# A change to a kernel

A Trainium2 kernel in raw Bass. Each change is traced through the code before it is run; then its result is given, and at the end why.

## The inputs

From the reference program:

~~~python
kernel_name = 'mk_adj_preln_d2_adj_r2_a414c7'
~~~

The reference program's inputs, by name, type and shape:

~~~text
x: float32 [32, 256, 384]
adj: float32 [32, 256, 256]
L0_gnn_W_left: float32 [2, 384, 384]
L0_gnn_W_right: float32 [2, 384, 384]
L0_gnn_W_lin: float32 [2, 384, 384]
L0_gnn_b_lin: float32 [2, 384]
L0_gnn_ln_a: float32 [2, 384]
L0_gnn_ln_b: float32 [2, 384]
L1_gnn_Wq: float32 [384, 384]
L1_gnn_Wk: float32 [384, 384]
L1_gnn_Wv: float32 [384, 384]
L1_gnn_bv: float32 [384]
L1_gnn_Wo: float32 [384, 384]
L1_gnn_bo: float32 [384]
~~~

## The kernel

This version passes the check below. Parts that the changes do not touch are left out, as marked.

~~~python
from contextlib import ExitStack
import concourse.bass as bass
from concourse import mybir
F32 = mybir.dt.float32
F32R = mybir.dt.float32r
ALU = mybir.AluOpType
ACT = mybir.ActivationFunctionType
AX = mybir.AxisListType
P = 128
GRAPHS, NODES, H = 32, 256, 384
LAYERS, HEADS = 2, 12
D = H // HEADS
KC = H // P
NB = NODES // P
HPC = P // D
PAIRS = HEADS * NB // 2
PPC = PAIRS // KC
EPS_PRE = 1e-5
EPS_STD = 1e-3
EPS_SUM = 1e-10
BIG = 3.4e38
TILE = {"T": 0, "G": NB, "H": NB + KC, "U": 2 * NB + KC, "X": 3 * NB + KC}
LAYER_TILES = 4 * NB + KC
SPLITS = NB + KC
PROJ = {("CT", 0): 0, ("CT", 1): 1, ("QK", 0): 2, ("QK", 1): 3, ("V", 0): 4, ("V", 1): 5, ("QK", 2): 6}
PROJ_SPLIT = {("CT", 0): 0, ("CT", 1): 1, ("QK", 0): 2, ("QK", 1): 3, ("QK", 2): 4}
OUT = {("O", 0): 0, ("O", 1): 1, ("O", 2): 2, ("Y", 0): 3, ("Y", 1): 4}
GNN_W = ["left0", "right0", "lin0", "left1", "right1", "lin1"]
WEIGHTS = GNN_W + ["q", "k", "v", "o"]
FIRST_WEIGHTS = 2
PROB_BUFS = 3
VECTORS = 8
SPREAD_DMAS = P // D
TENSOR_ORDER = (
    (2, "H", 1, 0), (3, "P", 1), (3, "P", 2), (2, "H", 1, 1), (3, "S", 6), (3, "P", 3), (2, "U", 1, 0),
    (2, "U", 1, 1), (3, "S", 7), (3, "O", 0), (3, "P", 4), (3, "P", 5), (3, "S", 8), (3, "S", 9), (2, "X", 1, 0),
    (2, "X", 1, 1), (1, "G", 0, 0), (3, "P", 6), (1, "G", 0, 1), (1, "G", 0, 2), (3, "P", 7), (1, "H", 0, 0),
    (1, "H", 0, 1), (1, "U", 0, 0), (2, "CT", 0), (2, "CT", 1), (1, "U", 0, 1), (3, "S", 10), (2, "QK", 0),
    (3, "O", 1), (3, "S", 11), (3, "P", 8), (1, "X", 0, 0), (1, "X", 0, 1), (3, "P", 9), (2, "QK", 1), (3, "P", 10),
    (3, "P", 11), (1, "T", 1, 0), (2, "V", 0), (3, "O", 2), (2, "S", 0), (2, "S", 1), (2, "V", 1), (1, "T", 1, 1),
    (3, "Y", 0), (3, "Y", 1), (0, "T", 0, 0), (2, "S", 2), (2, "P", 0), (1, "G", 1, 0), (2, "S", 3), (1, "G", 1, 1),
    (1, "G", 1, 2), (2, "S", 4), (0, "T", 0, 1), (2, "S", 5), (2, "QK", 2),
)
SCALAR_ORDER = (
    (3, "SC", 3), (3, "QK", 2), (3, "EX", 4), (3, "P", 1), (3, "P", 2), (3, "EX", 5), (3, "P", 3), (3, "SC", 4),
    (3, "SC", 5), (2, "E", 1, 0), (1, "T", 0, 0), (2, "E", 1, 1), (1, "T", 0, 1), (3, "EX", 6), (3, "P", 4),
    (3, "P", 5), (3, "EX", 7), (3, "SC", 6), (1, "G", 0, 0), (3, "EX", 8), (3, "O", 0), (3, "SC", 7), (3, "EX", 9),
    (1, "G", 0, 1), (3, "P", 6), (3, "P", 7), (1, "G", 0, 2), (2, "CT", 0), (2, "CT", 1), (1, "E", 0, 0),
    (3, "SC", 8), (1, "E", 0, 1), (2, "QK", 0), (3, "EX", 10), (3, "O", 1), (3, "P", 8), (3, "SC", 9),
    (3, "EX", 11), (3, "SC", 10), (3, "P", 9), (3, "SC", 11), (3, "P", 10), (3, "P", 11), (1, "T", 1, 0),
    (2, "QK", 1), (3, "O", 2), (2, "EX", 0), (1, "T", 1, 1), (2, "SC", 0), (2, "EX", 1), (2, "EX", 2),
    (1, "G", 1, 0), (2, "P", 0), (2, "EX", 3), (1, "G", 1, 1), (2, "SC", 1), (1, "G", 1, 2), (2, "SC", 2),
)
VECTOR_ORDER = (
    (3, "R", 3), (3, "S", 5), (3, "A", 4), (2, "G", 1, 2), (3, "A", 5), (3, "QK", 2), (0, "LNXa"), (3, "R", 4),
    (2, "H", 1, 0), (2, "H", 1, 1), (3, "S", 6), (3, "R", 5), (3, "A", 6), (2, "U", 1, 0), (2, "U", 1, 1),
    (3, "S", 7), (1, "T", 0, 0), (3, "A", 7), (3, "R", 6), (3, "S", 8), (1, "T", 0, 1), (2, "X", 1, 0), (3, "R", 7),
    (3, "S", 9), (2, "X", 1, 1), (2, "N", 1, 0), (1, "G", 0, 0), (2, "N", 1, 1), (1, "G", 0, 1), (2, "CLa"),
    (3, "O", 0), (1, "G", 0, 2), (2, "CNORM"), (1, "H", 0, 0), (1, "H", 0, 1), (1, "U", 0, 0), (2, "CT", 0),
    (2, "CT", 1), (3, "A", 8), (3, "R", 8), (1, "U", 0, 1), (3, "S", 10), (3, "A", 9), (3, "A", 10), (3, "R", 9),
    (2, "QK", 0), (3, "S", 11), (3, "A", 11), (3, "R", 10), (1, "X", 0, 0), (3, "R", 11), (1, "X", 0, 1),
    (1, "N", 0, 0), (1, "N", 0, 1), (1, "T", 1, 0), (2, "QK", 1), (2, "S", 0), (3, "O", 1), (3, "O", 2),
    (0, "LNXb"), (2, "S", 1), (2, "A", 0), (3, "Y", 0), (2, "R", 0), (2, "V", 0), (1, "T", 1, 1), (2, "A", 1),
    (2, "V", 1), (2, "R", 1), (2, "S", 2), (2, "A", 2), (2, "S", 3), (1, "G", 1, 0), (3, "Y", 1), (1, "G", 1, 1),
    (2, "A", 3), (2, "R", 2), (2, "S", 4),
)
GPSIMD_ORDER = (
    (2, "E", 1, 0), (2, "E", 1, 1), (3, "ACC"), (2, "X", 1, 0), (2, "X", 1, 1), (1, "MASK"), (2, "CLp"),
    (0, "LNXp"), (1, "E", 0, 0), (1, "E", 0, 1), (1, "X", 0, 0), (1, "X", 0, 1),
)
SYNC_ORDER = (
    (0, "ldx"), (3, "stack", 2), (4, "store"), (2, "ldres"), (1, "ldat"), (2, "stack", 0), (2, "ldac"), (0, "ldan"),
    (2, "stack", 1),
)
BANK = {
    ("G", 0, 0): 0, ("QK", 0): 0, ("S", 0): 0, ("T", 0, 0): 0, ("T", 1, 0): 0, ("G", 0, 2): 1, ("G", 1, 2): 1,
    ("O", 1): 1, ("P", 2): 1, ("S", 2): 1, ("S", 3): 1, ("U", 1, 1): 1, ("X", 1, 0): 1, ("Y", 0): 1, ("G", 1, 0): 2,
    ("O", 0): 2, ("S", 6): 2, ("U", 0, 1): 2, ("V", 0): 2, ("X", 0, 0): 2, ("CT", 1): 3, ("G", 0, 1): 3,
    ("P", 1): 3, ("P", 3): 3, ("P", 5): 3, ("QK", 1): 3, ("S", 11): 3, ("S", 4): 3, ("T", 1, 1): 3, ("H", 0, 0): 4,
    ("H", 1, 0): 4, ("O", 2): 4, ("P", 10): 4, ("S", 7): 4, ("S", 9): 4, ("Y", 1): 4, ("CT", 0): 5, ("G", 1, 1): 5,
    ("H", 1, 1): 5, ("P", 11): 5, ("P", 4): 5, ("P", 7): 5, ("S", 10): 5, ("S", 5): 5, ("X", 1, 1): 5, ("P", 6): 6,
    ("P", 8): 6, ("P", 9): 6, ("QK", 2): 6, ("S", 8): 6, ("U", 0, 0): 6, ("U", 1, 0): 6, ("V", 1): 6,
    ("H", 0, 1): 7, ("P", 0): 7, ("S", 1): 7, ("T", 0, 1): 7, ("X", 0, 1): 7,
}
BEHIND = max(s[0] for order in (TENSOR_ORDER, SCALAR_ORDER, VECTOR_ORDER, GPSIMD_ORDER, SYNC_ORDER) for s in order)
def steps_of(order, n):
    for behind, *step in order:
        g = n - behind
        if not isinstance(g, int) or 0 <= g < GRAPHS:
            yield g, tuple(step)
def tenant_before(n, at):
    bank = BANK[TENSOR_ORDER[at][1:]]
    for _ in range(2 * len(TENSOR_ORDER)):
        at -= 1
        if at < 0:
            at, n = len(TENSOR_ORDER) - 1, n - 1
        behind, *step = TENSOR_ORDER[at]
        g = n - behind
        if BANK[tuple(step)] == bank and (not isinstance(g, int) or 0 <= g < GRAPHS):
            return g, tuple(step)
    return None
def build(nc, x, adj, adj_t, w, vec, out):
    ctx = ExitStack()
    with ctx:
        def sb(name, shape, dt=F32):
            return ctx.enter_context(nc.sbuf_tensor(name, shape, dt))
        passed = ctx.enter_context(nc.semaphore("passed"))
        class Count:
            def __init__(self, name, per, unit=1):
                self.sem = ctx.enter_context(nc.semaphore(name))
                self.per, self.unit = per, unit
            def at(self, g, k):
                return g * (self.per * self.unit) + k * self.unit
            def due(self, g, k):
                value = self.at(g, k)
                return not isinstance(value, int) or value > 0
# ... lines 117 to 125 left out
        x_in = sb("x_in", [P, NB, H])
        adj_n = sb("adj_n", [P, NB, NODES])
        adj_tr = sb("adj_tr", [P, NB, NODES])
# ... lines 129 to 136 left out
        x1 = sb("x1", [P, NB, H])
# ... lines 138 to 146 left out
        adj_c = sb("adj_c", [P, NB, NODES])
# ... lines 148 to 152 left out
        acc = sb("acc", [P, NB, H])
# ... lines 154 to 168 left out
        banks = [ctx.enter_context(nc.psum_tensor(f"ps_bank{i}", [P, 512], F32)) for i in range(8)]
        vec_loaded = ctx.enter_context(nc.semaphore("vec_loaded"))
        pieces = [(k, c) for k in WEIGHTS for c in range(KC)]
        stages = [prob_t[:, :, :, :].rearrange("p a b c -> p (a b c)")[:, i * H:(i + 1) * H] for i in range(5)]
        piece_loaded = [ctx.enter_context(nc.semaphore(f"piece_loaded{i}")) for i in range(len(stages))]
        piece_hi = ctx.enter_context(nc.semaphore("piece_hi"))
        piece_lo = ctx.enter_context(nc.semaphore("piece_lo"))
        consts = ctx.enter_context(nc.semaphore("consts"))
        x_loaded = Count("x_loaded", 1, 16)
        xres_loaded = Count("xres_loaded", 1, 16)
        adjn_loaded = Count("adjn_loaded", 1, 16)
        adjt_loaded = Count("adjt_loaded", 1, 16)
        adjc_loaded = Count("adjc_loaded", 1, 16)
        out_stored = Count("out_stored", 1, 16)
# ... lines 183 to 185 left out
        def by_layer(name, per):
            return [Count(f"{name}{l}", per) for l in range(LAYERS)]
        mask_ready = Count("mask_ready", 1)
        gnn_full = by_layer("gnn_full", LAYER_TILES)
# ... lines 190 to 193 left out
        att_ready = by_layer("att_ready", NB)
# ... lines 195 to 200 left out
        h_next = by_layer("h_next", NB)
        c_chain = Count("c_chain", 5)
        c_rstd_ready = Count("c_rstd_ready", 1)
        c_normed = Count("c_normed", NB)
        acc_ready = Count("acc_ready", NB)
        proj_full = Count("proj_full", len(PROJ))
        proj_free = Count("proj_free", len(PROJ))
        out_full = Count("out_full", len(OUT))
        out_free = Count("out_free", len(OUT))
        proj_hi = Count("proj_hi", len(PROJ_SPLIT))
        spread = [Count("spread0", 2 * SPREAD_DMAS, 16), Count("spread1", SPREAD_DMAS, 16)]
        score_full = Count("score_full", PAIRS)
        score_free = Count("score_free", PAIRS)
        any_ready = Count("any_ready", PAIRS)
        exp_ready = Count("exp_ready", PAIRS)
        inv_ready = Count("inv_ready", PAIRS)
        scale_ready = Count("scale_ready", PAIRS)
        prob_ready = Count("prob_ready", PAIRS)
        pT_full = Count("pT_full", PAIRS)
        pT_free = Count("pT_free", PAIRS)
        out_hi = Count("out_hi", KC)
        def tile_index(kind, i):
            return TILE[kind] + i
        def node_cols(s):
            return slice((NB - 1 - s) * P, (NB - s) * P)
        def layer_before(g, l):
            return (g, 0) if l else (g - 1, 1)
        block = ctx.enter_context(nc.Block())
        @block.sync
        def _(sp):
            def load_piece(i):
                if i >= len(stages):
                    sp.wait_ge(piece_lo, i - len(stages) + 1)
                k, c = pieces[i]
                sp.dma_start(stages[i % len(stages)], w[WEIGHTS.index(k), c * P:(c + 1) * P, :])\
                    .then_inc(piece_loaded[i % len(stages)], 16)
            def load_x(g):
                l0_tiles = tile_index("T", NB)
                if gnn_full[0].due(g - 1, l0_tiles):
                    sp.wait_ge(gnn_full[0].sem, gnn_full[0].at(g - 1, l0_tiles))
                    sp.sem_inc(passed, 1)
                sp.dma_start(x_in[:, :, :], x[g].rearrange("(s p) h -> p s h", p=P)).then_inc(x_loaded.sem, 16)
            def load_adj_n(g):
                if mask_ready.due(g, 0):
                    sp.wait_ge(mask_ready.sem, mask_ready.at(g, 0))
                    sp.sem_inc(passed, 1)
                sp.dma_start(adj_n[:, :, :], adj[g].rearrange("(s p) j -> p s j", p=P)).then_inc(adjn_loaded.sem, 16)
            def load_adj_tr(g):
                if att_ready[1].due(g, 0):
                    sp.wait_ge(att_ready[1].sem, att_ready[1].at(g, 0))
                    sp.sem_inc(passed, 1)
                sp.dma_start(adj_tr[:, :, :], adj_t[g].rearrange("s p j -> p s j")).then_inc(adjt_loaded.sem, 16)
            def load_adj_c(g):
                if score_free.due(g, 0):
                    sp.wait_ge(score_free.sem, score_free.at(g, 0))
                    sp.sem_inc(passed, 1)
                sp.dma_start(adj_c[:, :, :], adj[g].rearrange("(s p) j -> p s j", p=P))\
                    .then_inc(adjc_loaded.sem, 16)
            def load_residual(g):
                if acc_ready.due(g, 0):
                    sp.wait_ge(acc_ready.sem, acc_ready.at(g, 0))
                    sp.sem_inc(passed, 1)
                    sp.wait_ge(c_normed.sem, c_normed.at(g, 0))
                    sp.sem_inc(passed, 1)
                sp.dma_start(x1[:, :, :], x[g].rearrange("(s p) h -> p s h", p=P)).then_inc(xres_loaded.sem, 16)
            def stack_parts(g, c):
                sp.wait_ge(proj_free.sem, proj_free.at(g, PROJ["QK", c] + 1))
                sp.sem_inc(passed, 1)
                h, pairs = ((g - 1, PAIRS), (g - 1, 2 * PPC), (g, PPC))[c]
                if score_full.due(h, pairs):
                    sp.wait_ge(score_full.sem, score_full.at(h, pairs))
                    sp.sem_inc(passed, 1)
                for d in range(P // D):
                    q_part, k_part = d % 2, 2 + d // 2
                    sp.dma_start(qk_stack[d * D:(d + 1) * D, c % 2, :, :, :].bitcast(F32),
                                 qk_parts[:, q_part:k_part + 1:k_part - q_part, :].bitcast(F32))\
                        .then_inc(spread[c % 2].sem, 16)
            def store_out(g):
                sp.wait_ge(out_free.sem, out_free.at(g, len(OUT)))
                sp.sem_inc(passed, 1)
                sp.dma_start(out[g].rearrange("(s p) h -> p s h", p=P), acc[:, :, :]).then_inc(out_stored.sem, 16)
            early = {("ldx",), ("ldan",), ("ldat",), ("ldres",)}
            def iteration(n):
                for g, step in steps_of(SYNC_ORDER, n):
                    kind = step[0]
                    if isinstance(g, int) and (g == 0 and step in early or g == 1 and kind == "ldx"):
                        continue
                    if kind == "ldx":
                        load_x(g)
                    elif kind == "ldan":
                        load_adj_n(g)
                    elif kind == "ldat":
                        load_adj_tr(g)
                    elif kind == "ldres":
                        load_residual(g)
                    elif kind == "ldac":
                        load_adj_c(g)
                    elif kind == "stack":
                        stack_parts(g, step[1])
                    elif kind == "store":
                        store_out(g)
            load_x(0)
            for i in range(3 * KC):
                load_piece(i)
            for i, t in enumerate([b_lin[0], b_lin[1], ln_a[0], ln_a[1], ln_b[0], ln_b[1], b_v, b_o]):
                sp.dma_start(t[:, :], vec[i:i + 1, :].to_broadcast([P, H])).then_inc(vec_loaded, 16)
            load_adj_n(0)
            load_adj_tr(0)
            load_residual(0)
            load_x(1)
            for i in range(3 * KC, len(pieces)):
                load_piece(i)
            for n in range(BEHIND + 1):
                iteration(n)
            with sp.Fori(BEHIND + 1, GRAPHS) as n:
                iteration(n)
            for n in range(GRAPHS, GRAPHS + BEHIND):
                iteration(n)
            sp.wait_ge(out_stored.sem, out_stored.at(GRAPHS, 0))
            sp.sem_inc(passed, 1)
        @block.gpsimd
        def _(pool):
            def build_masks(g):
                pool.wait_ge(adjn_loaded.sem, adjn_loaded.at(g, 1))
                pool.sem_inc(passed, 1)
                pool.wait_ge(adjt_loaded.sem, adjt_loaded.at(g, 1))
                pool.sem_inc(passed, 1)
                last_u = tile_index("U", NB)
                if gnn_free[1].due(g - 1, last_u):
                    pool.wait_ge(gnn_free[1].sem, gnn_free[1].at(g - 1, last_u))
                    pool.sem_inc(passed, 1)
                for b in range(NB):
                    pool.affine_select(out=mask[:, b, 0:P], in_=adj_tr[:, b, 0:P], compare_op=ALU.is_ge, fill=0.0,
                                       base=0, pattern=[[-1, P]], channel_multiplier=1)
                    src = adj_n[:, 0, P:2 * P] if b == 0 else adj_tr[:, 1, P:2 * P]
                    pool.tensor_scalar(mask[:, b, P:2 * P], src, 1.0, 0.0, ALU.mult, ALU.add)
                    last = pool.affine_select(out=mask[:, b, 2 * P:3 * P], in_=adj_n[:, b, b * P:(b + 1) * P],
                                              compare_op=ALU.is_ge, fill=0.0, base=-1, pattern=[[1, P]],
                                              channel_multiplier=-1)
                last.then_inc(mask_ready.sem, 1)
            def iteration(n):
                for g, step in steps_of(GPSIMD_ORDER, n):
                    kind = step[0]
                    if kind == "LNXp":
                        pool.wait_ge(x_chain.sem, x_chain.at(g, 5))
                        pool.tensor_tensor(x_rstd[:, :], x_var[:, :], power[:, 1, :], ALU.pow)\
                            .then_inc(x_rstd_ready.sem, 1)
                    elif kind == "CLp":
                        pool.wait_ge(c_chain.sem, c_chain.at(g, 5))
                        pool.tensor_tensor(c_rstd[:, :], c_var[:, :], power[:, 1, :], ALU.pow)\
                            .then_inc(c_rstd_ready.sem, 1)
                    elif kind == "ACC":
                        if isinstance(g, int) and g == 0:
                            pool.wait_ge(vec_loaded, 16 * VECTORS)
                        if out_stored.due(g, 0):
                            pool.wait_ge(out_stored.sem, out_stored.at(g, 0))
                        pool.wait_ge(h_next[1].sem, h_next[1].at(g, NB))
                        for s in range(NB):
                            pool.tensor_tensor(acc[:, s, :], x1[:, s, :], b_o[:, :], ALU.add)\
                                .then_inc(acc_ready.sem, 1)
                    elif kind == "MASK":
                        build_masks(g)
                    elif kind == "E":
                        _, l, j = step
                        pool.wait_ge(u_exp[l].sem, u_exp[l].at(g, j + 1))
                        pool.tensor_tensor(att[:, j, 0:NODES], att[:, j, 0:NODES], adj_tr[:, j, :], ALU.mult)\
                            .then_inc(att_ready[l].sem, 1)
                    elif kind == "X":
                        _, l, s = step
                        pool.wait_ge(z_stats[l].sem, z_stats[l].at(g, 2 * s + 2))
                        pool.tensor_tensor(std[:, s:s + 1], mean_var[:, s, 1:2], power[:, 0, 0:1], ALU.pow)\
                            .then_inc(z_std[l].sem, 1)
            pool.memset(power[:, 0, :], 0.5).then_inc(consts, 1)
            pool.memset(power[:, 1, :], -0.5).then_inc(consts, 1)
            pool.memset(h_lin[:, :, H:H + 2], 1.0).then_inc(consts, 1)
            pool.memset(ident[:, :], 0.0).then_inc(consts, 1)
            pool.wait_ge(consts, 4)
            pool.affine_select(out=ident[:, :], in_=ident[:, :], compare_op=ALU.not_equal, fill=1.0, base=0,
                               pattern=[[-1, P]], channel_multiplier=1).then_inc(consts, 1)
            for n in range(BEHIND + 1):
                iteration(n)
            with pool.Fori(BEHIND + 1, GRAPHS) as n:
                iteration(n)
            for n in range(GRAPHS, GRAPHS + BEHIND):
                iteration(n)
        @block.scalar
        def _(act):
            def split_piece(i):
                k, c = pieces[i]
                act.wait_ge(piece_loaded[i % len(stages)], 16 * (i // len(stages) + 1))
                act.activation(w_hi[k][:, c, :], stages[i % len(stages)], ACT.Copy).then_inc(piece_hi, 1)
            def iteration(n):
                for g, step in steps_of(SCALAR_ORDER, n):
                    kind = step[0]
                    if kind == "T":
                        _, l, s = step
                        h, m = layer_before(g, l)
                        last_u = tile_index("U", NB)
                        if gnn_full[m].due(h, last_u):
                            act.wait_ge(gnn_full[m].sem, gnn_full[m].at(h, last_u))
                        act.wait_ge(gnn_full[l].sem, gnn_full[l].at(g, tile_index("T", s) + 1))
                        tile = banks[BANK[step]]
                        act.activation(hT_hi[:, :, node_cols(s)], tile[:, 0:H].rearrange("p (c m) -> p c m", c=KC),
                                       ACT.Relu).then_inc(gnn_hi[l].sem, 1)
                    elif kind == "G":
                        _, l, c = step
                        act.wait_ge(gnn_full[l].sem, gnn_full[l].at(g, tile_index("G", c) + 1))
                        act.activation(g_hi[:, c, :], banks[BANK[step]][:, :], ACT.Copy).then_inc(gnn_hi[l].sem, 1)
                    elif kind == "E":
                        _, l, j = step
                        act.wait_ge(u_masked[l].sem, u_masked[l].at(g, j + 1))
                        act.activation(att[:, j, 0:NODES], att[:, j, 0:NODES], ACT.Exp, scale=float(H) ** -0.5)\
                            .then_inc(u_exp[l].sem, 1)
                    elif kind == "CT":
                        s = step[1]
                        if proj_full.due(g, 0):
                            act.wait_ge(proj_full.sem, proj_full.at(g, 0))
                        act.wait_ge(proj_full.sem, proj_full.at(g, PROJ[step] + 1))
                        act.activation(cT_hi[:, :, s * P:(s + 1) * P],
                                       banks[BANK[step]][:, 0:H].rearrange("p (c m) -> p c m", c=KC), ACT.Relu)\
                            .then_inc(proj_hi.sem, 1)
                    elif kind == "QK":
                        c = step[1]
                        h, half, copies = ((g - 1, 0, 2), (g, 0, 1), (g, 1, 1))[c]
                        if spread[half].due(h, SPREAD_DMAS * copies):
                            act.wait_ge(spread[half].sem, spread[half].at(h, SPREAD_DMAS * copies))
                        act.wait_ge(proj_full.sem, proj_full.at(g, PROJ[step] + 1))
                        tile = banks[BANK[step]]
                        act.activation(qk_parts[:, 0, :], tile[:, 0:NODES], ACT.Copy, scale=0.5 * float(H) ** -0.5)
                        act.activation(qk_parts[:, 2, :], tile[:, NODES:2 * NODES], ACT.Copy).then_inc(proj_hi.sem, 1)
                    elif kind == "EX":
                        k = step[1]
                        if pT_full.due(g, k + 1 - PROB_BUFS):
                            act.wait_ge(pT_full.sem, pT_full.at(g, k + 1 - PROB_BUFS))
                        act.wait_ge(score_free.sem, score_free.at(g, k + 1))
                        for i in range(2):
                            col = 2 * k + i
# ... lines 438 to 441 left out
                    elif kind == "SC":
                        k = step[1]
                        act.wait_ge(scale_ready.sem, scale_ready.at(g, k + 1))
                        for i in range(2):
                            col = 2 * k + i
# ... lines 447 to 449 left out
                    elif kind == "P":
# ... lines 451 to 453 left out
                        if k % PPC == 0 and out_full.due(h, done):
                            act.wait_ge(out_full.sem, out_full.at(h, done))
                        act.wait_ge(pT_full.sem, pT_full.at(g, k + 1))
                        act.activation(prob_t[:, :, 2 * pr:2 * pr + 2, qb * P:(qb + 1) * P],
                                       banks[BANK[step]][:, :].rearrange("p (a b m) -> p a b m", a=NB, b=2), ACT.Copy)\
                            .then_inc(pT_free.sem, 1)
                    elif kind == "O":
                        c = step[1]
                        if c == 0 and out_full.due(g, 0):
                            act.wait_ge(out_full.sem, out_full.at(g, 0))
                        act.wait_ge(out_full.sem, out_full.at(g, OUT[step] + 1))
                        act.activation(oT_hi[:, c, :], banks[BANK[step]][:, 0:NODES], ACT.Copy)\
                            .then_inc(out_hi.sem, 1)
# ... lines 467 to 475 left out
        def _(dve):
            def split_piece(i):
                k, c = pieces[i]
                dve.wait_ge(piece_hi, i + 1)
                dve.tensor_tensor(w_lo[k][:, c, :], stages[i % len(stages)], w_hi[k][:, c, :].bitcast(F32),
                                  ALU.subtract).then_inc(piece_lo, 1)
            def split_later_piece(i):
                k, c = pieces[i]
                dve.wait_ge(piece_loaded[i % len(stages)], 16 * (i // len(stages) + 1))
                dve.tensor_copy(w_hi[k][:, c, :], stages[i % len(stages)]).then_inc(piece_hi, 1)
                split_piece(i)
            def pre_norm_stats(g, src, st, mv, var, chain):
                for s in range(NB):
                    dve.bn_stats(st[:, s, :], src[:, s, :]).then_inc(chain.sem, 1)
                for s in range(NB):
                    dve.wait_ge(chain.sem, chain.at(g, s + 1))
                    dve.sem_inc(passed, 1)
                    dve.bn_aggr(mv[:, s, :], st[:, s, :]).then_inc(chain.sem, 1)
                dve.wait_ge(chain.sem, chain.at(g, 4))
                dve.tensor_scalar(var[:, :], mv[:, :, 1:2].rearrange("p s o -> p (s o)"), EPS_PRE, None, ALU.add)\
                    .then_inc(chain.sem, 1)
            def lo_relu(dst, tile, hi, cols, free):
                dve.scalar_tensor_tensor(out=dst[:, :, cols], in0=tile[:, 0:H].rearrange("p (c m) -> p c m", c=KC),
                                         scalar=0.0, in1=hi[:, :, cols].bitcast(F32),
                                         op0=ALU.max, op1=ALU.subtract).then_inc(free.sem, 1)
            def gnn_norm_stats(g, l, s):
                tile = banks[BANK["X", l, s]]
                dve.wait_ge(gnn_full[l].sem, gnn_full[l].at(g, tile_index("X", s) + 1))
                dve.bn_stats(stats[:, s, :], tile[:, 0:H]).then_inc(z_stats[l].sem, 1)
                dve.tensor_scalar(eps_sum[:, s:s + 1], tile[:, H:H + 1], EPS_SUM, EPS_STD, ALU.add, ALU.mult)\
# ... lines 506 to 513 left out
            def gnn_norm_finish(g, l, s):
# ... lines 515 to 520 left out
                dve.wait_ge(z_inv[l].sem, z_inv[l].at(g, s + 1))
                dve.wait_ge(gnn_free[l].sem, gnn_free[l].at(g, tile_index("X", s) + 1))
                fin = dve.scalar_tensor_tensor(out=z[:, s, :], in0=z[:, s, :], scalar=rstd[:, s:s + 1],
                                               in1=ln_b[l][:, :], op0=ALU.mult, op1=ALU.add)
                if l < LAYERS - 1:
                    fin.then_inc(h_next[l].sem, 1)
                else:
                    fin.then_inc(z_part.sem, 1)
                    dve.wait_ge(z_part.sem, z_part.at(g, s + 1))
                    dve.wait_ge(xres_loaded.sem, xres_loaded.at(g, 1))
                    dve.scalar_tensor_tensor(out=x1[:, s, :], in0=z[:, s, :], scalar=0.0, in1=x1[:, s, :],
                                             op0=ALU.max, op1=ALU.add).then_inc(h_next[l].sem, 1)
            def iteration(n):
                for g, step in steps_of(VECTOR_ORDER, n):
# ... lines 535 to 537 left out
                    if kind == "LNXa":
                        dve.wait_ge(x_loaded.sem, x_loaded.at(g, 1))
                        pre_norm_stats(g, x_in, x_stats, x_mv, x_var, x_chain)
                    elif kind == "LNXb":
# ... lines 542 to 548 left out
                    elif kind == "CNORM":
                        if proj_full.due(g - 1, PROJ["CT", NB - 1] + 1):
                            dve.wait_ge(proj_full.sem, proj_full.at(g - 1, PROJ["CT", NB - 1] + 1))
                        dve.wait_ge(c_rstd_ready.sem, c_rstd_ready.at(g, 1))
                        for s in range(NB):
                            dve.tensor_scalar(c_norm[:, s, :], x1[:, s, :], c_mv[:, s, 0:1], c_rstd[:, s:s + 1],
                                              ALU.subtract, ALU.mult).then_inc(c_normed.sem, 1)
                    elif kind == "T":
                        _, l, s = step
# ... lines 558 to 564 left out
                    elif kind == "H":
                        _, l, s = step
                        h, m = layer_before(g, l)
                        if s == 0 and gnn_full[m].due(h, LAYER_TILES):
                            dve.wait_ge(gnn_full[m].sem, gnn_full[m].at(h, LAYER_TILES))
                        if isinstance(g, int) and g == 0:
                            dve.wait_ge(vec_loaded, 16 * VECTORS)
                        dve.wait_ge(gnn_full[l].sem, gnn_full[l].at(g, tile_index("H", s) + 1))
                        dve.tensor_tensor(h_lin[:, s, 0:H], banks[BANK[step]][:, 0:H], b_lin[l][:, :], ALU.add)\
                            .then_inc(gnn_free[l].sem, 1)
                    elif kind == "U":
                        _, l, j = step
                        t = tile_index("U", j)
                        dve.wait_ge(mask_ready.sem, mask_ready.at(g, 1))
                        dve.wait_ge(gnn_full[l].sem, gnn_full[l].at(g, t + 1))
                        dve.tensor_tensor(att[:, j, :], banks[BANK[step]][:, 0:3 * P], mask[:, j, :], ALU.mult)\
                            .then_inc(gnn_free[l].sem, 1)
# ... lines 582 to 600 left out
                    elif kind == "V":
                        s = step[1]
                        if s == 0 and out_full.due(g - 1, OUT["O", KC - 1] + 1):
                            dve.wait_ge(out_full.sem, out_full.at(g - 1, OUT["O", KC - 1] + 1))
                        dve.wait_ge(proj_full.sem, proj_full.at(g, PROJ[step] + 1))
                        dve.tensor_tensor(v[:, s, :], banks[BANK[step]][:, 0:H], b_v[:, :], ALU.add)\
                            .then_inc(proj_free.sem, 1)
                    elif kind == "S":
                        k = step[1]
                        qb = k % PPC // 2
                        if k == 0:
                            dve.wait_ge(adjc_loaded.sem, adjc_loaded.at(g, 1))
                            dve.sem_inc(passed, 1)
                        if exp_ready.due(g, k - 1):
# ... lines 615 to 621 left out
                        for i in range(2):
                            col = 2 * k + i
                            ins = dve.tensor_tensor_reduce(neg_t[:, k % 2, i, :],
                                                           banks[BANK[step]][:, i * NODES:(i + 1) * NODES],
                                                           adj_c[:, qb, :], -2.0, BIG, ALU.add, ALU.min,
                                                           neg_max[:, col:col + 1])
                        ins.then_inc(score_free.sem, 1)
                    elif kind == "A":
                        k = step[1]
                        dve.wait_ge(score_free.sem, score_free.at(g, k + 1))
                        dve.tensor_reduce(any_t[:, 2 * k:2 * k + 2], neg_t[:, k % 2, :, :], AX.X, ALU.max,
                                          apply_absolute_value=True).then_inc(any_ready.sem, 1)
# ... lines 634 to 643 left out
                    elif kind == "O":
                        c = step[1]
                        dve.wait_ge(out_hi.sem, out_hi.at(g, c + 1))
                        dve.tensor_tensor(oT_lo[:, c, :], banks[BANK[step]][:, 0:NODES], oT_hi[:, c, :].bitcast(F32),
                                          ALU.subtract).then_inc(out_free.sem, 1)
                    elif kind == "Y":
                        s = step[1]
                        dve.wait_ge(acc_ready.sem, acc_ready.at(g, NB))
                        dve.wait_ge(out_full.sem, out_full.at(g, OUT[step] + 1))
                        dve.tensor_tensor(acc[:, s, :], banks[BANK[step]][:, 0:H], acc[:, s, :], ALU.add)\
                            .then_inc(out_free.sem, 1)
            dve.wait_ge(consts, 5)
            later_pieces = list(range(FIRST_WEIGHTS * KC, len(pieces)))
# ... lines 657 to 668 left out
        def _(pe):
            def product(dst, stationary, moving, chunks=KC):
                terms = [(c, a, b) for c in range(chunks) for a, b in ((0, 0), (0, 1), (1, 0))]
                for i, (c, a, b) in enumerate(terms):
                    ins = pe.matmul(dst, stationary(a, c), moving(b, c), start=i == 0, stop=i == len(terms) - 1)
                return ins
            hT, cT, gT, oT = (hT_hi, hT_lo), (cT_hi, cT_lo), (g_hi, g_lo), (oT_hi, oT_lo)
            wt = (w_hi, w_lo)
            def wait_for_bank(n, at):
# ... lines 678 to 682 left out
                if kind in TILE:
                    pe.wait_ge(gnn_free[step[1]].sem, gnn_free[step[1]].at(g, tile_index(kind, step[2]) + 1))
                elif step in PROJ:
                    pe.wait_ge(proj_free.sem, proj_free.at(g, PROJ[step] + 1))
                elif step in OUT:
                    pe.wait_ge(out_free.sem, out_free.at(g, OUT[step] + 1))
                elif kind == "S":
                    pe.wait_ge(score_free.sem, score_free.at(g, step[1] + 1))
                elif kind == "P":
                    pe.wait_ge(pT_free.sem, pT_free.at(g, step[1] + 1))
            def iteration(n):
                for at, (behind, *step) in enumerate(TENSOR_ORDER):
# ... lines 695 to 701 left out
                    if kind == "T":
# ... lines 703 to 708 left out
                        for c in range(KC):
                            ins = pe.transpose(tile[:, c * P:(c + 1) * P], src[:, s, c * P:(c + 1) * P], ident[:, :])
                        ins.then_inc(gnn_full[l].sem, 1)
                    elif kind == "G":
                        _, l, c = step
                        if c == 0:
                            if first:
                                pe.wait_ge(piece_lo, KC * (3 * l + 2))
                            pe.wait_ge(gnn_free[l].sem, gnn_free[l].at(g, tile_index("T", NB)))
                        for i, side in enumerate(("left", "right")):
                            ins = product(tile[:, i * NODES:(i + 1) * NODES],
                                          lambda a, k: wt[a][f"{side}{l}"][:, k, c * P:(c + 1) * P],
                                          lambda b, k: hT[b][:, k, :])
                        ins.then_inc(gnn_full[l].sem, 1)
                    elif kind == "H":
                        _, l, s = step
                        if first and s == 0:
                            pe.wait_ge(piece_lo, KC * (3 * l + 3))
                        product(tile[:, 0:H], lambda a, k: hT[a][:, k, node_cols(s)],
                                lambda b, k: wt[b][f"lin{l}"][:, k, :]).then_inc(gnn_full[l].sem, 1)
                    elif kind == "U":
                        _, l, j = step
                        if j == 0:
                            pe.wait_ge(gnn_free[l].sem, gnn_free[l].at(g, tile_index("G", KC)))
                        lead = P if j == 0 else 0
                        product(tile[:, 0:3 * P], lambda a, k: hT[a][:, k, node_cols(j)],
                                lambda b, k: gT[b][:, k, lead:lead + 3 * P]).then_inc(gnn_full[l].sem, 1)
                    elif kind == "X":
                        _, l, s = step
                        if s == 0:
                            pe.wait_ge(gnn_free[l].sem, gnn_free[l].at(g, tile_index("H", NB)))
                            pe.wait_ge(att_ready[l].sem, att_ready[l].at(g, NB))
                        for j in range(NB):
                            col = (s if j == 0 else 1 - s) * P
                            ins = pe.matmul(tile[:, 0:H + 1], att[:, j, col:col + P], h_lin[:, j, 0:H + 1],
                                            start=j == 0, stop=j == NB - 1)
                        ins.then_inc(gnn_full[l].sem, 1)
                    elif kind == "CT":
                        s = step[1]
                        pe.wait_ge(c_normed.sem, c_normed.at(g, s + 1))
                        for c in range(KC):
                            ins = pe.transpose(tile[:, c * P:(c + 1) * P], c_norm[:, s, c * P:(c + 1) * P],
                                               ident[:, :])
                        ins.then_inc(proj_full.sem, 1)
                    elif kind == "QK":
                        c = step[1]
                        if c == 0:
                            if first:
                                pe.wait_ge(piece_lo, len(pieces))
                            pe.wait_ge(proj_free.sem, proj_free.at(g, PROJ["CT", NB - 1] + 1))
                        for i, key in enumerate(("q", "k")):
                            ins = product(tile[:, i * NODES:(i + 1) * NODES],
# ... lines 761 to 799 left out
                    elif kind == "Y":
                        s = step[1]
                        pe.wait_ge(out_free.sem, out_free.at(g, KC))
                        product(tile[:, 0:H], lambda a, k: oT[a][:, k, s * P:(s + 1) * P],
                                lambda b, k: wt[b]["o"][:, k, :]).then_inc(out_full.sem, 1)
# ... lines 805 to 811 left out
def kernel(**inputs):
# ... lines 813 to 816 left out
    adj = a["adj"]
    blocks = adj.transpose(0, 2, 1).reshape(GRAPHS, NB, P, NB, P)
    adj_t = np.stack([blocks[:, 0], blocks[:, 1, :, ::-1]], axis=1).reshape(GRAPHS, NB, P, NODES)
# ... lines 820 to 834 left out
    args = [nc.dram_tensor(k, t.shape, mybir.dt.from_np(t.dtype), kind="ExternalInput").ap() for k, t in arrays.items()]
    args.append(nc.dram_tensor("out", (GRAPHS, NODES, H), F32, kind="ExternalOutput").ap())
# ... lines 837 to 839 left out
~~~

## The check

Each version is built for the chip and then run in the instruction-level simulator with its race detector on. The run must end, and the outputs must be finite and agree with the reference within bounds. A version can fail by a data race, a semaphore race, a deadlock, NaN or inf, wrong values, a read of memory that it has not written, or a refusal by the build. The simulator fills memory that was never written with NaN and refuses most reads of bytes that still belong to an earlier tile.

## Change 1, to the kernel above

~~~diff
--- before.py
+++ after.py
@@ -43,13 +43,14 @@
 )
 SCALAR_ORDER = (
     (3, "SC", 3), (3, "QK", 2), (3, "EX", 4), (3, "P", 1), (3, "P", 2), (3, "EX", 5), (3, "P", 3), (3, "SC", 4),
-    (3, "SC", 5), (2, "E", 1, 0), (1, "T", 0, 0), (2, "E", 1, 1), (1, "T", 0, 1), (3, "EX", 6), (3, "P", 4),
-    (3, "P", 5), (3, "EX", 7), (3, "SC", 6), (1, "G", 0, 0), (3, "EX", 8), (3, "O", 0), (3, "SC", 7), (3, "EX", 9),
-    (1, "G", 0, 1), (3, "P", 6), (3, "P", 7), (1, "G", 0, 2), (2, "CT", 0), (2, "CT", 1), (1, "E", 0, 0),
-    (3, "SC", 8), (1, "E", 0, 1), (2, "QK", 0), (3, "EX", 10), (3, "O", 1), (3, "P", 8), (3, "SC", 9),
-    (3, "EX", 11), (3, "SC", 10), (3, "P", 9), (3, "SC", 11), (3, "P", 10), (3, "P", 11), (1, "T", 1, 0),
-    (2, "QK", 1), (3, "O", 2), (2, "EX", 0), (1, "T", 1, 1), (2, "SC", 0), (2, "EX", 1), (2, "EX", 2),
-    (1, "G", 1, 0), (2, "P", 0), (2, "EX", 3), (1, "G", 1, 1), (2, "SC", 1), (1, "G", 1, 2), (2, "SC", 2),
+    (3, "SC", 5), (2, "E", 1, 0), (1, "T", 0, 0), (2, "E", 1, 1), (1, "T", 0, 1), (0, "ldx"), (3, "EX", 6),
+    (3, "P", 4), (3, "P", 5), (3, "EX", 7), (3, "SC", 6), (1, "G", 0, 0), (3, "EX", 8), (3, "O", 0), (3, "SC", 7),
+    (3, "EX", 9), (1, "G", 0, 1), (3, "P", 6), (3, "P", 7), (1, "G", 0, 2), (2, "CT", 0), (2, "CT", 1),
+    (1, "E", 0, 0), (3, "SC", 8), (1, "ldat"), (1, "E", 0, 1), (0, "ldan"), (2, "QK", 0), (3, "EX", 10),
+    (3, "O", 1), (3, "P", 8), (3, "SC", 9), (3, "EX", 11), (2, "ldac"), (3, "SC", 10), (3, "P", 9), (3, "SC", 11),
+    (3, "P", 10), (3, "P", 11), (1, "T", 1, 0), (2, "QK", 1), (3, "O", 2), (2, "EX", 0), (1, "T", 1, 1),
+    (4, "store"), (2, "SC", 0), (2, "EX", 1), (2, "EX", 2), (1, "G", 1, 0), (2, "P", 0), (2, "ldres"), (2, "EX", 3),
+    (1, "G", 1, 1), (2, "SC", 1), (1, "G", 1, 2), (2, "SC", 2),
 )
 VECTOR_ORDER = (
     (3, "R", 3), (3, "S", 5), (3, "A", 4), (2, "G", 1, 2), (3, "A", 5), (3, "QK", 2), (0, "LNXa"), (3, "R", 4),
@@ -69,8 +70,7 @@
     (0, "LNXp"), (1, "E", 0, 0), (1, "E", 0, 1), (1, "X", 0, 0), (1, "X", 0, 1),
 )
 SYNC_ORDER = (
-    (0, "ldx"), (3, "stack", 2), (4, "store"), (2, "ldres"), (1, "ldat"), (2, "stack", 0), (2, "ldac"), (0, "ldan"),
-    (2, "stack", 1),
+    (3, "stack", 2), (2, "stack", 0), (2, "stack", 1),
 )
 BANK = {
     ("G", 0, 0): 0, ("QK", 0): 0, ("S", 0): 0, ("T", 0, 0): 0, ("T", 1, 0): 0, ("G", 0, 2): 1, ("G", 1, 2): 1,
@@ -225,6 +225,42 @@
             return slice((NB - 1 - s) * P, (NB - s) * P)
         def layer_before(g, l):
             return (g, 0) if l else (g - 1, 1)
+        def load_x(queue, g):
+            l0_tiles = tile_index("T", NB)
+            if gnn_full[0].due(g - 1, l0_tiles):
+                queue.wait_ge(gnn_full[0].sem, gnn_full[0].at(g - 1, l0_tiles))
+                queue.sem_inc(passed, 1)
+            queue.dma_start(x_in[:, :, :], x[g].rearrange("(s p) h -> p s h", p=P)).then_inc(x_loaded.sem, 16)
+        def load_adj_n(queue, g):
+            if mask_ready.due(g, 0):
+                queue.wait_ge(mask_ready.sem, mask_ready.at(g, 0))
+                queue.sem_inc(passed, 1)
+            queue.dma_start(adj_n[:, :, :], adj[g].rearrange("(s p) j -> p s j", p=P)).then_inc(adjn_loaded.sem, 16)
+        def load_adj_tr(queue, g):
+            if att_ready[1].due(g, 0):
+                queue.wait_ge(att_ready[1].sem, att_ready[1].at(g, 0))
+                queue.sem_inc(passed, 1)
+            queue.dma_start(adj_tr[:, :, :], adj_t[g].rearrange("s p j -> p s j")).then_inc(adjt_loaded.sem, 16)
+        def load_adj_c(queue, g):
+            if score_free.due(g, 0):
+                queue.wait_ge(score_free.sem, score_free.at(g, 0))
+                queue.sem_inc(passed, 1)
+            queue.dma_start(adj_c[:, :, :], adj[g].rearrange("(s p) j -> p s j", p=P))\
+                .then_inc(adjc_loaded.sem, 16)
+        def load_residual(queue, g):
+            if acc_ready.due(g, 0):
+                queue.wait_ge(acc_ready.sem, acc_ready.at(g, 0))
+                queue.sem_inc(passed, 1)
+                queue.wait_ge(c_normed.sem, c_normed.at(g, 0))
+                queue.sem_inc(passed, 1)
+            queue.dma_start(x1[:, :, :], x[g].rearrange("(s p) h -> p s h", p=P)).then_inc(xres_loaded.sem, 16)
+        def store_out(queue, g):
+            queue.wait_ge(out_free.sem, out_free.at(g, len(OUT)))
+            queue.sem_inc(passed, 1)
+            queue.dma_start(out[g].rearrange("(s p) h -> p s h", p=P), acc[:, :, :]).then_inc(out_stored.sem, 16)
+        LOADS = {"ldx": load_x, "ldan": load_adj_n, "ldat": load_adj_tr, "ldres": load_residual,
+                 "ldac": load_adj_c, "store": store_out}
+        FIRST_LOADED = {"ldx": 2, "ldan": 1, "ldat": 1, "ldres": 1, "ldac": 0, "store": 0}
         block = ctx.enter_context(nc.Block())
         @block.sync
         def _(sp):
@@ -234,35 +270,6 @@
                 k, c = pieces[i]
                 sp.dma_start(stages[i % len(stages)], w[WEIGHTS.index(k), c * P:(c + 1) * P, :])\
                     .then_inc(piece_loaded[i % len(stages)], 16)
-            def load_x(g):
-                l0_tiles = tile_index("T", NB)
-                if gnn_full[0].due(g - 1, l0_tiles):
-                    sp.wait_ge(gnn_full[0].sem, gnn_full[0].at(g - 1, l0_tiles))
-                    sp.sem_inc(passed, 1)
-                sp.dma_start(x_in[:, :, :], x[g].rearrange("(s p) h -> p s h", p=P)).then_inc(x_loaded.sem, 16)
-            def load_adj_n(g):
-                if mask_ready.due(g, 0):
-                    sp.wait_ge(mask_ready.sem, mask_ready.at(g, 0))
-                    sp.sem_inc(passed, 1)
-                sp.dma_start(adj_n[:, :, :], adj[g].rearrange("(s p) j -> p s j", p=P)).then_inc(adjn_loaded.sem, 16)
-            def load_adj_tr(g):
-                if att_ready[1].due(g, 0):
-                    sp.wait_ge(att_ready[1].sem, att_ready[1].at(g, 0))
-                    sp.sem_inc(passed, 1)
-                sp.dma_start(adj_tr[:, :, :], adj_t[g].rearrange("s p j -> p s j")).then_inc(adjt_loaded.sem, 16)
-            def load_adj_c(g):
-                if score_free.due(g, 0):
-                    sp.wait_ge(score_free.sem, score_free.at(g, 0))
-                    sp.sem_inc(passed, 1)
-                sp.dma_start(adj_c[:, :, :], adj[g].rearrange("(s p) j -> p s j", p=P))\
-                    .then_inc(adjc_loaded.sem, 16)
-            def load_residual(g):
-                if acc_ready.due(g, 0):
-                    sp.wait_ge(acc_ready.sem, acc_ready.at(g, 0))
-                    sp.sem_inc(passed, 1)
-                    sp.wait_ge(c_normed.sem, c_normed.at(g, 0))
-                    sp.sem_inc(passed, 1)
-                sp.dma_start(x1[:, :, :], x[g].rearrange("(s p) h -> p s h", p=P)).then_inc(xres_loaded.sem, 16)
             def stack_parts(g, c):
                 sp.wait_ge(proj_free.sem, proj_free.at(g, PROJ["QK", c] + 1))
                 sp.sem_inc(passed, 1)
@@ -275,39 +282,18 @@
                     sp.dma_start(qk_stack[d * D:(d + 1) * D, c % 2, :, :, :].bitcast(F32),
                                  qk_parts[:, q_part:k_part + 1:k_part - q_part, :].bitcast(F32))\
                         .then_inc(spread[c % 2].sem, 16)
-            def store_out(g):
-                sp.wait_ge(out_free.sem, out_free.at(g, len(OUT)))
-                sp.sem_inc(passed, 1)
-                sp.dma_start(out[g].rearrange("(s p) h -> p s h", p=P), acc[:, :, :]).then_inc(out_stored.sem, 16)
-            early = {("ldx",), ("ldan",), ("ldat",), ("ldres",)}
             def iteration(n):
                 for g, step in steps_of(SYNC_ORDER, n):
-                    kind = step[0]
-                    if isinstance(g, int) and (g == 0 and step in early or g == 1 and kind == "ldx"):
-                        continue
-                    if kind == "ldx":
-                        load_x(g)
-                    elif kind == "ldan":
-                        load_adj_n(g)
-                    elif kind == "ldat":
-                        load_adj_tr(g)
-                    elif kind == "ldres":
-                        load_residual(g)
-                    elif kind == "ldac":
-                        load_adj_c(g)
-                    elif kind == "stack":
-                        stack_parts(g, step[1])
-                    elif kind == "store":
-                        store_out(g)
-            load_x(0)
+                    stack_parts(g, step[1])
+            load_x(sp, 0)
             for i in range(3 * KC):
                 load_piece(i)
             for i, t in enumerate([b_lin[0], b_lin[1], ln_a[0], ln_a[1], ln_b[0], ln_b[1], b_v, b_o]):
                 sp.dma_start(t[:, :], vec[i:i + 1, :].to_broadcast([P, H])).then_inc(vec_loaded, 16)
-            load_adj_n(0)
-            load_adj_tr(0)
-            load_residual(0)
-            load_x(1)
+            load_adj_n(sp, 0)
+            load_adj_tr(sp, 0)
+            load_residual(sp, 0)
+            load_x(sp, 1)
             for i in range(3 * KC, len(pieces)):
                 load_piece(i)
             for n in range(BEHIND + 1):
@@ -392,7 +378,10 @@
             def iteration(n):
                 for g, step in steps_of(SCALAR_ORDER, n):
                     kind = step[0]
-                    if kind == "T":
+                    if kind in LOADS:
+                        if not isinstance(g, int) or g >= FIRST_LOADED[kind]:
+                            LOADS[kind](act, g)
+                    elif kind == "T":
                         _, l, s = step
                         h, m = layer_before(g, l)
                         last_u = tile_index("U", NB)
~~~

### Trace

1. Hunks in order.
 - `SCALAR_ORDER`: gains `(0,"ldx")` after `(1,"T",0,1)`, `(1,"ldat")` after `(3,"SC",8)`, `(0,"ldan")` after `(1,"E",0,1)`, `(2,"ldac")` after `(3,"EX",11)`, `(4,"store")` after `(1,"T",1,1)` and `(2,"ldres")` after `(2,"P",0)`.
 - `SYNC_ORDER`: keeps only the three stack steps.
 - Shared helpers `load_x` to `store_out` take a `queue`; buffers x_in, adj_n, adj_tr, adj_c, x1, acc; semaphores x_loaded, adjn_loaded, adjt_loaded, adjc_loaded, xres_loaded, out_stored, passed. `LOADS` and `FIRST_LOADED` are new.
 - sync block: the old helpers and the `early` filter go; the preloads become `load_x(sp, 0)`, `load_adj_n(sp, 0)`, `load_adj_tr(sp, 0)`, `load_residual(sp, 0)`, `load_x(sp, 1)`.
 - scalar block: a `kind in LOADS` branch calls the helper with `act`.

2. Is BEHIND altered? The old maximum was 4, from `(4,"store")` in `SYNC_ORDER`; the same tuple is now in `SCALAR_ORDER`, and `BEHIND` takes the maximum over all five orders. It stays 4, so n = 0..4 are unrolled, the loop covers 5..31, and the tail covers 32..35.

3. Is each graph loaded exactly once? The old filter skipped g = 0 for ldx, ldan, ldat and ldres, and g = 1 for ldx. `FIRST_LOADED` gives ldx 2, ldan, ldat and ldres 1, ldac and store 0. The sync block preloads x for 0 and 1 and the other three for 0. Counts match: 32 of each. In the dynamic loop `not isinstance(g, int)` issues every step, and there n is at least 5, so the smallest g is 1 (store); no skipped graph falls in it.

4. Are the operands legal on the new queue? The DMAs move F32 to F32, between DRAM and SBUF, with no cast. The Trainium skill's DMA page puts plain DMAs from ACT and SP both on the hardware descriptor path. That closes legality. The bytes themselves are unchanged, so no space sum is needed.

5. The waits now sit in ACT's in-order stream. For each moved load the question is whether the ACT steps in front of it need something that only happens after the load. Start with ldx, whose first ACT instance is g = 2 at n = 2. Its guard is `queue.wait_ge(gnn_full[0].sem, gnn_full[0].at(g - 1, l0_tiles))`, that is, the two T transposes of graph 1. ACT's own `(1,"T",0,1)` just ahead, at n = 2 also graph 1, waits `gnn_full[0].at(1, 2)`, the same value. The guard adds nothing there.

6. What does x_loaded gate? On the vector engine `LNXa` does `dve.wait_ge(x_loaded.sem, x_loaded.at(g, 1))`. For g = 2, with per 1 and unit 16, the value is 2*16 + 16 = 48. The sync block's two x loads supply 32. The missing 16 come only from ACT's ldx at n = 2.

7. What is ahead of ldx on ACT at n = 2? Steps with behind 3 have g = -1 and are skipped. The remaining prefix is `(2,"E",1,0)` with g = 0, `(1,"T",0,0)` with g = 1, `(2,"E",1,1)` with g = 0, `(1,"T",0,1)` with g = 1, then ldx with g = 2.

8. What does `(2,"E",1,0)` need? It runs `act.wait_ge(u_masked[l].sem, u_masked[l].at(g, j + 1))` with l = 1, g = 0, j = 0: value 1 on u_masked[1]. It then exponentiates `att[:, 0, 0:NODES]`. Those bytes come from the vector step U, `dve.tensor_tensor(att[:, j, :], banks[BANK[step]][:, 0:3 * P], mask[:, j, :], ALU.mult)`. The u_masked increment itself is in the left-out lines right after that instruction. The printed GpSimd and sync code never increments it, and it has to follow the masked product, which only the vector engine writes.

9. Where is that U in the vector stream at n = 2? `VECTOR_ORDER` begins R 3, S 5, A 4, `(2,"G",1,2)`, A 5, `(3,"QK",2)`, `(0,"LNXa")`, R 4, `(2,"H",1,0)`, `(2,"H",1,1)`, S 6, R 5, A 6, `(2,"U",1,0)`. At n = 2 the behind-3 steps drop out. The live order is G(1,2) of graph 0, LNXa of graph 2, H(1,0), H(1,1), U(1,0) of graph 0. U follows LNXa in the same instruction stream.

10. Is that a cycle? The vector engine stops in LNXa until x_loaded reaches 48. The final 16 come from ACT's ldx of graph 2. ACT reaches ldx only after E(1,0) of graph 0, which needs U(1,0) of graph 0, which the vector engine reaches only after LNXa. The Trainium skill states that ScalarE and VectorE queues are strict FIFO, so neither can step around its wait. The cycle is closed.

11. Could an earlier iteration have already released E? u_masked[1] at value 1 belongs to graph 0's first layer-1 U, and `(2,"U",1,0)` has g = 0 first at n = 2. No earlier instance exists. Before the change ldx stood first in `SYNC_ORDER`, on a queue that does not carry E, and the guard of the load for graph 2 needed only graph 1's transposes.

12. Does later work show the same shape? At n = 3 ACT also has `(3,"SC",4)` ahead of ldx, waiting on scale_ready at 5. The vector step R 4 stands after LNXa; its body is left out, so the scale_ready producer is not established. This is not needed for the finding.

13. The remaining moved loads, briefly. `(1,"ldat")` first acts for g = 1 at n = 2, as does `(0,"ldan")` for g = 2 (g = 1 acts at n = 1, behind `mask_ready.at(1, 0)` = 1). At n = 1 the mask of graph 0 is the GpSimd step `(1,"MASK")` with g = 0 in that same iteration. It needs adj_n and adj_tr of graph 0, preloaded by sync, and its gnn_free guard is not due. ACT's E(0,0) of graph 0 stands earlier and already depends on U, which waits `mask_ready.at(0, 1)`. So that ldan goes through.

14. Could a race come before? Up to the stuck ldx, the only DMA issued by ACT is ldan of graph 1 at n = 1. It is guarded by mask_ready value 1, posted by the last read of adj_n in `build_masks`. The earlier tensor_scalar and affine_select reads there are on the same GpSimd stream and partitions. No fault is found ahead of the stop.

15. Weighing: the ldx cycle rests on two in-order streams and one semaphore value, 48 against 32, and holds on every schedule at n = 2. Stores of graph 0 come at n = 4, so no output is written first. The forecast is that ACT waits in E and the vector engine waits in LNXa for ever: a deadlock.

Verdict before the run: it deadlocks (chance of passing: 3 in 100).

### Result

The version deadlocked.

~~~text
DeadlockException: Deadlock detected!
simulate(): machine quiescent with 12 timeline(s) still parked — deadlock:
  Core 0: DVE waits for ACT, ACT waits for DVE.
  The program has branches, so an instruction said to be still to come may never run.
  Core 0: DVE is stuck at I-2042 (BNStats, kernel.py:478): x_loaded (Sem110) is 32 and must be >= 48. ACT I-631 (DMACopy, kernel.py:233) would add 16, but comes 7 instructions after I-620, where ACT is stuck; 3 more instructions would add to it.
  Core 0: ACT is stuck at I-620 (Activation, kernel.py:401): u_masked1 (Sem127) is 0 and must be >= 1. DVE I-2063 (TensorTensor, kernel.py:572) would add 1, but comes 13 instructions after I-2042, where DVE is stuck; 11 more instructions would add to it.
  Core 0: PL is stuck at I-326 (TensorTensor, kernel.py:352): u_exp1 (Sem129) is 0 and must be >= 1. ACT I-620 (Activation, kernel.py:401) would a
~~~

## Trying a fix

Step 10 found this cycle: DVE's BNStats is LNXa at 32 against 48, and ACT's Activation is E(1,0) at 0 against 1. ldx must precede E. ldat, ldres and store have the same slip: each stands behind ACT work that its own transfer releases.

~~~diff
--- before.py
+++ after.py
@@ -43,12 +43,13 @@
 )
 SCALAR_ORDER = (
+    (0, "ldx"), (4, "store"),
     (3, "SC", 3), (3, "QK", 2), (3, "EX", 4), (3, "P", 1), (3, "P", 2), (3, "EX", 5), (3, "P", 3), (3, "SC", 4),
-    (3, "SC", 5), (2, "E", 1, 0), (1, "T", 0, 0), (2, "E", 1, 1), (1, "T", 0, 1), (0, "ldx"), (3, "EX", 6),
+    (3, "SC", 5), (2, "E", 1, 0), (1, "T", 0, 0), (2, "E", 1, 1), (1, "T", 0, 1), (1, "ldat"), (2, "ldres"), (3, "EX", 6),
     (3, "P", 4), (3, "P", 5), (3, "EX", 7), (3, "SC", 6), (1, "G", 0, 0), (3, "EX", 8), (3, "O", 0), (3, "SC", 7),
     (3, "EX", 9), (1, "G", 0, 1), (3, "P", 6), (3, "P", 7), (1, "G", 0, 2), (2, "CT", 0), (2, "CT", 1),
-    (1, "E", 0, 0), (3, "SC", 8), (1, "ldat"), (1, "E", 0, 1), (0, "ldan"), (2, "QK", 0), (3, "EX", 10),
+    (1, "E", 0, 0), (3, "SC", 8), (1, "E", 0, 1), (0, "ldan"), (2, "QK", 0), (3, "EX", 10),
     (3, "O", 1), (3, "P", 8), (3, "SC", 9), (3, "EX", 11), (2, "ldac"), (3, "SC", 10), (3, "P", 9), (3, "SC", 11),
     (3, "P", 10), (3, "P", 11), (1, "T", 1, 0), (2, "QK", 1), (3, "O", 2), (2, "EX", 0), (1, "T", 1, 1),
-    (4, "store"), (2, "SC", 0), (2, "EX", 1), (2, "EX", 2), (1, "G", 1, 0), (2, "P", 0), (2, "ldres"), (2, "EX", 3),
+    (2, "SC", 0), (2, "EX", 1), (2, "EX", 2), (1, "G", 1, 0), (2, "P", 0), (2, "EX", 3),
     (1, "G", 1, 1), (2, "SC", 1), (1, "G", 1, 2), (2, "SC", 2),
 )
~~~

At the head, ldx and store wait only for T and Y of the previous iteration. After E(1,1), ldat's guard needs GpSimd's E steps and ldres's needs ACC, which store releases. MASK, N and CNORM can then run before ACT's E(0,0) and CT. Guards and counts stay as they were, so no new data race is expected. The risk is a further cycle through left-out waits, such as those of SC and R. Chance of passing: 87 in 100.

The patched version passed the check.

The run confirms that the four moves together end the deadlock; no run tested one move alone, and the patched version was not run on a chip. It cures the fault and keeps all six transfers on ACT. The forecast counts SC among the "left-out waits", but SC's wait on scale_ready is printed; R's body is left out. Given up: SC 3 and EX 4 now stand behind two guards. Any place for ldx before `(2, "E", 1, 0)` would clear E at n = 2. From n = 3 on, `(3, "SC", 4)` is live as well, and R 4 stands after LNXa; if R's left-out body posts scale_ready, ldx must precede SC 4 too.

## Why change 1 failed

The rule, read from the code, is that a wait may not stand ahead, in an in-order stream, of a step that the wait's producer in another stream must itself wait for. In the passing kernel ldx headed `SYNC_ORDER`, a queue with no E.

By the same rule `(4, "store")` stood behind CT, which needs CNORM, then CLp, which GpSimd reaches only after ACC has waited for out_stored.

Chip, not run: the Trainium skill makes engine queues FIFO, but also says a sequencer waits only for earlier instructions to be dispatched. Whether the DMA trigger could pass the parked Activation is therefore not settled.

The trace in hindsight. The forecast was right. Steps 7 to 10 decided it, and they hold. Step 13 names `(1, "ldat")` but passes over its own cycle at n = 2: it stands behind `(1, "E", 0, 0)` of graph 1, whose U needs a MASK that waits for adjt_loaded of 32, of which the preload gives 16. It does not examine ldres or store either; the patched version moves all three, and no run reached their cycles. Step 8 rested on left-out lines for the u_masked producer; the message settles that a DVE TensorTensor makes it. Step 10 leaned on "strict FIFO" for a DMA trigger, which the Trainium skill states of engine queues; the message shows the simulator holding I-631 behind I-620. Step 12 left the producer of scale_ready open, and the results do not settle it.

To carry over. When a load or store moves from a queue of its own into a compute engine's ordered steps, list the waits ahead of it at the first iteration that issues it and at each later one where more steps ahead of it become live, and check that no producer of those waits stands behind a consumer of that transfer, directly or through waits on other streams. Do this for every transfer moved, since the first deadlock hides the others.
